# A change to a kernel

A Trainium2 kernel in raw Bass. Each change is traced through the code before it is run; then its result is given, and at the end why.

## The inputs

The reference program's inputs, by name, type and shape:

~~~text
x: float32 [6250, 256]
src: int32 [206250]
dst: int32 [206250]
L0_gnn_W: float32 [256, 256]
L0_gnn_att_src: float32 [8, 32]
L0_gnn_att_dst: float32 [8, 32]
L0_gnn_bias: float32 [256]
L0_gnn_ln_scale: float32 [256]
L0_gnn_ln_bias: float32 [256]
L0_ffn_router_w1: float32 [256, 128]
L0_ffn_router_b1: float32 [128]
L0_ffn_router_w2: float32 [128, 6]
L0_ffn_router_b2: float32 [6]
L0_ffn_expert_w1: float32 [6, 256, 256]
L0_ffn_expert_b1: float32 [6, 256]
L0_ffn_expert_w2: float32 [6, 256, 256]
L0_ffn_expert_b2: float32 [6, 256]
L0_ffn_expert_w3: float32 [6, 256, 256]
L0_ffn_expert_b3: float32 [6, 256]
~~~

## The kernel

This version passes the check below. Parts that the changes do not touch are left out, as marked.

~~~python
from contextlib import ExitStack
import concourse.bass as bass
from concourse import mybir
ALU = mybir.AluOpType
ACT = mybir.ActivationFunctionType
AX = mybir.AxisListType
F32 = mybir.dt.float32
I32 = mybir.dt.int32
U32 = mybir.dt.uint32
P = 128
N = 6250
NE = 206250
D = 256
H = 8
C = D // H
HC = C + 1
ROW = H * HC
NW = -(-N // P)
NPAD = NW * P
EPP = -(-NE // P)
IT = 4
IE = IT * P
GI = 4
GT = GI * IT
NG_MIN = -(-(NE // IE + NW) // GI)
TRIPS = -(-(NG_MIN - 3) // 3)
NG = 3 * TRIPS + 3
NI = NG * GI
LE = NI * IE
NX = 6
RH = 128
BIG = 1e30
SLOPE = 0.2
EPS = 1e-5
TG = 7
NTG = NW // TG
TOK = TG * P
HT = TOK // 2
class Links:
    def __init__(self, engine, sem):
        self.engine, self.sem, self.n, self.trip, self.per_trip = engine, sem, 0, None, 0
    def mark(self, ins):
        ins.then_inc(self.sem, 1)
        self.n += 1
        return self.n if self.trip is None else self.trip * self.per_trip + self.n
    def need(self, mark):
        self.engine.wait_ge(self.sem, mark)
    def link(self, ins):
        self.need(self.mark(ins))
    def enter(self, trip, per_trip):
        self.n -= per_trip
        self.trip, self.per_trip, self.start = trip, per_trip, self.n
    def leave(self, trips):
        assert self.n - self.start == self.per_trip, (self.n - self.start, self.per_trip)
        self.n += self.per_trip * trips
        self.trip = None
def at_least(engine, sem, value):
    if not (isinstance(value, int) and value <= 0):
        engine.wait_ge(sem, value)
def turn(trip, k):
    return 3 * trip + k, trip + k // 3, k % 3
def build(nc, io):
    with ExitStack() as ctx:
        def sb(name, shape, dt=F32):
            return ctx.enter_context(nc.sbuf_tensor(name, shape, dt))
        def ps(name, shape):
            return ctx.enter_context(nc.psum_tensor(name, shape, F32))
        def sem(name):
            return ctx.enter_context(nc.semaphore(name))
        x_d, src_d, dst_d = io["x"], io["src"], io["dst"]
        out_d = io["out"]
        rows_d = nc.dram_tensor("rows_d", (NPAD, ROW), F32).ap()
        adst_d = nc.dram_tensor("adst_d", (NPAD, H), F32).ap()
        xn_d = nc.dram_tensor("xn_d", (NPAD, D), F32).ap()
        sums_d = nc.dram_tensor("sums_d", (NI * P, ROW), F32).ap()
        arena = sb("arena", [P, 3 * GT * ROW])
        X = arena[:, 0:NW * D].rearrange("p (t d) -> p t d", t=NW)
        G = arena[:, :].rearrange("p (b t c) -> p b t c", b=3, t=GT)
        slot = lambda i, k: GI * k + i
        S = sb("S", [P, 3, GT, P])
        ST = sb("ST", [P, GT, P])
        ident = sb("ident", [P, P])
        ones = sb("ones", [P, P])
        lane = sb("lane", [P, P])
        lane_p = sb("lane_p", [P, 1])
        item_end = sb("item_end", [P, GT])
        winb = sb("winb", [P, NI])
        reset = sb("reset", [P, NI])
        table = sb("table", [1, NI, 2], I32)
        sums_idx = sb("sums_idx", [P, NW], U32)
        eps = sb("eps", [P, 1])
        last_i = sb("last_i", [P, 1], I32)
# ... lines 93 to 103 left out
        before = sb("before", [NW, NW])
# ... lines 105 to 138 left out
        F = sb("F", [GI * H, IE])
# ... lines 140 to 145 left out
        M = sb("M", [P, GI + 1, H])
        xm = sb("xm", [P, GI, H])
        R = sb("R", [P, 3, GI + 1, 2 * H])
# ... lines 149 to 153 left out
        scaled = sb("scaled", [P, ROW])
        acc = sb("acc", [P, 3, GI, ROW])
        b0 = ps("b0", [P, 512])
        b1 = ps("b1", [P, 512])
        b2 = ps("b2", [P, 512])
        b3 = ps("b3", [P, 512])
        b4 = ps("b4", [P, 512])
        b5 = ps("b5", [P, 512])
        b6 = ps("b6", [P, 512])
        b7 = ps("b7", [P, 512])
        idx_ps = b7[:, 0:3 * GT].rearrange("p (n t) -> p n t", n=3)
        mt_ps = b7[:, 64:64 + GI * (H + 1)].rearrange("p (i h) -> p i h", i=GI)
        ex_ps = b2[:, 0:GT * 2 * H].rearrange("p (t h) -> p t h", t=GT)
        s_const = sem("s_const")
        s_ld = sem("s_ld")
        s_apart = sem("s_apart")
        s_last = sem("s_last")
        s_w = sem("s_w")
        s_x = sem("s_x")
        s_v = sem("s_v")
        s_below = sem("s_below")
        s_rowcnt = sem("s_rowcnt")
        s_rowno = sem("s_rowno")
# ... lines 177 to 193 left out
        s_eld = [sem(f"s_eld{b}") for b in range(3)]
        s_nld = [sem(f"s_nld{b}") for b in range(3)]
        s_cast = sem("s_cast")
        s_rend = sem("s_rend")
        s_idxp = sem("s_idxp")
        s_gidx = sem("s_gidx")
        s_prep = sem("s_prep")
        s_gath = [sem(f"s_gath{b}") for b in range(3)]
        s_S = sem("s_S")
        s_stp = sem("s_stp")
        s_st = sem("s_st")
        s_sT = sem("s_sT")
        s_gap = sem("s_gap")
        s_scan = sem("s_scan")
        s_FP = sem("s_FP")
        s_Fe = sem("s_Fe")
        s_mt = sem("s_mt")
        s_R = sem("s_R")
        s_da = sem("s_da")
# ... lines 213 to 217 left out
        s_pm = sem("s_pm")
        s_acc = sem("s_acc")
        s_sums = [sem(f"s_sums{b}") for b in range(3)]
        def carve(space, at, *shape):
            n = 1
            for q in shape:
                n *= q
            names = " ".join("abcd"[:len(shape)])
            sizes = {"abcd"[i]: q for i, q in enumerate(shape[:-1])}
            return space[:, at:at + n].rearrange(f"p ({names}) -> p {names}", **sizes), at + n
# ... lines 228 to 242 left out
        EB = sb("EB", [P, 2, NX, 2])
        RB2 = sb("RB2", [P, NX])
        VEC = sb("VEC", [P, 3, D])
# ... lines 246 to 295 left out
        NLAY = 2 + NX * 8
        NCOMB = TG * (NX + 1)
        def apart(engine):
            engine.sem_inc(s_apart, 1)
        def rows_stored(engine):
            engine.wait_ge(s_hst[0], 48 * (NTG // 2 + 1))
            engine.wait_ge(s_hst[1], 48 * (NTG // 2))
# ... lines 303 to 305 left out
        def _(sp):
# ... lines 307 to 327 left out
            def store_rows(g, b):
                sp.wait_ge(s_hrow, TG * (g + 1))
                tiles = lambda dram: dram[bass.ds(g * TOK, TOK), :].rearrange("(t p) c -> p t c", p=P)
                sp.dma_start(tiles(rows_d), hrow[b][:, :, 0:ROW]).then_inc(s_hst[b], 16)
                sp.dma_start(tiles(adst_d), hrow[b][:, :, ROW:ROW + H]).then_inc(s_hst[b], 16)
                sp.dma_start(tiles(xn_d), xn_s[b][:, :, :]).then_inc(s_hst[b], 16)
            for g in range(3):
# ... lines 335 to 340 left out
            def load_edges(j, q, b):
                at_least(sp, s_cast, 2 * (j - 2))
                for i in range(GI):
                    start = sp.value_load(table[0:1, bass.ds(GI * j + i, 1), 0], min_val=0, max_val=LE - IE)
                    sp.dma_start(erow[IT * i:IT * i + IT, b, 0:P],
                                 src_d[bass.ds(start, IE)].rearrange("(k e) -> k e", k=IT)).then_inc(s_eld[b], 16)
                    d = dst_d[bass.ds(start + 1, IE + 1)]
                    sp.dma_start(erow[IT * i:IT * i + IT, b, P:2 * P + 1],
                                 bass.AP(d.tensor, d.offset, [[P, IT], [1, P + 1]])).then_inc(s_eld[b], 16)
                    sp.dma_start(hrep[H * i:H * i + H, b, :],
                                 dst_d[bass.ds(start, IE + 1)].partition_broadcast(H)).then_inc(s_eld[b], 16)
            def load_nodes(j, q, b):
                at_least(sp, s_ex, j - 2)
                for i in range(GI):
                    node = sp.value_load(table[0:1, bass.ds(GI * j + i, 1), 1], min_val=0, max_val=NPAD - P)
                    sp.dma_start(R[:, b, 1 + i, 0:H], adst_d[bass.ds(node, P), :]).then_inc(s_nld[b], 16)
# ... lines 357 to 364 left out
            load_nodes(*turn(NG // 3, -1))
            sp.wait_ge(s_pm, GI * NG)
            def load_node_group(g):
                at_least(sp, s_tp4, 4 * g)
                nodes = bass.ds(g * TOK, TOK)
                for n, dram in enumerate((x_d, xn_d)):
                    sp.dma_start(XL[:, n, :, :], dram[nodes, :].rearrange("(t p) d -> p t d", p=P)).then_inc(s_xl, 16)
            def store_nodes(g, b):
                sp.wait_ge(s_comb, NCOMB * (g + 1))
                sp.dma_start(out_d[bass.ds(g * TOK, TOK), :].rearrange("(t p) d -> p t d", p=P),
                             X1[:, b, :, :]).then_inc(s_out[b], 16)
# ... lines 376 to 391 left out
        def _(pool):
            iota = lambda o, pat, m: pool.iota(o, pattern=pat, base=0, channel_multiplier=m,
                                               allow_small_or_imprecise_dtypes=True)
            pool.memset(ident[:, :], 0.0).then_inc(s_ld, 1)
            pool.memset(diffm[:, :], 0.0).then_inc(s_ld, 1)
            pool.memset(before[:, :], 1.0).then_inc(s_ld, 1)
            pool.memset(tailc[:, :], 0.0).then_inc(s_ld, 1)
            pool.memset(item_end[:, :], 0.0).then_inc(s_ld, 1)
            pool.memset(ones[:, :], 1.0).then_inc(s_const, 1)
            pool.memset(eps[:, :], EPS).then_inc(s_const, 1)
            iota(thr[:, :], [[P, NW + 1]], 0).then_inc(s_const, 1)
            iota(thr_p[:, :], [[0, 1]], P).then_inc(s_const, 1)
# ... lines 404 to 407 left out
            iota(expert[:, :, :], [[0, TG], [1, NX]], 0).then_inc(s_const, 1)
            pool.memset(prob[:, :, :], -1.0).then_inc(s_const, 1)
            def select(m, pat, base, mult, op, fill):
                return pool.affine_select(out=m, in_=m, compare_op=op, fill=fill, base=base,
                                          pattern=pat, channel_multiplier=mult)
            pool.wait_ge(s_ld, 5)
            select(ident[:, :], [[-1, P]], 0, 1, ALU.not_equal, 1.0).then_inc(s_const, 1)
            select(before[:, :], [[1, NW]], 0, -1, ALU.is_gt, 0.0).then_inc(s_const, 1)
            select(tailc[:, :], [[0, 1]], -(NW - 1), 1, ALU.not_equal, 1e6).then_inc(s_const, 1)
            e = item_end[:, :].rearrange("p (i k) -> p i k", k=IT)
            select(e, [[0, GI], [1, IT]], -(IT - 1 + P - 1), 1, ALU.not_equal, 1.0).then_inc(s_const, 1)
            select(diffm[:, :], [[-1, NW]], 0, 1, ALU.not_equal, -1.0).then_inc(s_ld, 1)
            pool.wait_ge(s_ld, 6)
            select(diffm[:, :], [[-1, NW]], -1, 1, ALU.not_equal, 1.0).then_inc(s_const, 1)
            pool.wait_ge(s_rowno, 1)
            dst_pp = dst_d[0:P * EPP].rearrange("(p e) -> p e", p=P)
            pool.indirect_dma_start(found, None, dst_pp,
                                    bass.IndirectOffsetOnAxis(ap=rowno_u[:, 0:1], axis=0)).then_inc(s_row, 16)
            rows_stored(pool)
            def gather(j, q, b):
                pool.wait_ge(s_gidx, j + 1)
                at_least(pool, s_pm, GI * (j - 2))
                apart(pool)
                for t in range(GT):
                    pool.indirect_dma_start(G[:, b, slot(t // IT, t % IT), :], None, rows_d,
                                            bass.IndirectOffsetOnAxis(ap=gidx[:, b, t:t + 1], axis=0)
                                            ).then_inc(s_gath[b], 16)
            for k in range(3):
                gather(*turn(0, k))
            with pool.Fori(1, NG // 3) as trip:
                for k in range(3):
                    gather(*turn(trip, k))
            for b in range(3):
                pool.wait_ge(s_sums[b], 16 * (NG // 3))
            for g in range(NTG):
                at_least(pool, s_smfree, g)
                for t in range(TG):
                    pool.indirect_dma_start(SM[:, t, :], None, sums_d,
# ... lines 446 to 448 left out
        def _(dve):
# ... lines 450 to 465 left out
            v.link(dve.tensor_scalar(nit_i[:, 1:2], nit_i[:, 0:1], IE.bit_length() - 1, None,
                                     ALU.arith_shift_right))
            dve.tensor_scalar(nit[:, :], nit_i[:, 1:2], 1.0, None, ALU.max).then_inc(s_nit, 1)
            dve.wait_ge(s_i0, 1)
            v.link(dve.tensor_copy(i0[:, :], b2[0:NW, 0:1]))
# ... lines 471 to 477 left out
            v.link(dve.tensor_scalar(i1t[:, :], i1[:, :], float(NI), -1.0, ALU.min, ALU.add))
            dve.tensor_scalar(diagl[:, :], ident[0:NW, 0:NW], i1t[:, 0:1], None, ALU.mult).then_inc(s_diagl, 1)
            dve.wait_ge(s_lists, 1)
            v.link(dve.tensor_copy(winb[:, :], b3[:, 0:NI]))
            dve.tensor_copy(table[0:1, :, 1], winb[0:1, :])
            dve.scalar_tensor_tensor(out=table[0:1, :, 0], in0=iota_i[0:1, :], scalar=float(IE),
                                     in1=b4[0:1, 0:NI], op0=ALU.mult, op1=ALU.add).then_inc(s_items, 1)
            v.link(dve.memset(reset[:, 0:1], -BIG))
            v.link(dve.tensor_tensor(reset[:, 1:NI], winb[:, 1:NI], winb[:, 0:NI - 1], ALU.not_equal))
# ... lines 487 to 489 left out
            for c in range(2):
# ... lines 491 to 496 left out
                v.link(dve.tensor_copy(heads[:, :, C], wa[:, c, 0, :]))
                dve.tensor_copy(Wcat[:, c, ROW:ROW + H], wa[:, c, 1, :]).then_inc(s_wcat, 1)
            dve.wait_ge(s_x, 16 * NTG)
            def node_group(g, b, used):
                xg = X[:, bass.ds(g * TG, TG), :]
                for t in range(TG):
                    one = dve.bn_stats(stat[:, t, :], xg[:, t, :])
                v.link(one)
                apart(dve)
                for t in range(TG):
                    one = dve.bn_aggr(mv[:, b, t, :], stat[:, t, :])
                one.then_inc(s_var, 1)
                dve.wait_ge(s_sd, g + 1)
                v.link(dve.reciprocal(rs[:, b, :], sd[:, b, :]))
                at_least(dve, s_hst[b], 48 * used)
                for t in range(TG + 1):
                    if t < TG:
                        dve.tensor_scalar(xn_s[b][:, t, :], xg[:, t, :], mv[:, b, t, 0:1], rs[:, b, t:t + 1],
                                          ALU.subtract, ALU.mult).then_inc(s_xn, 1)
                    if t:
                        n = TG * g + t - 1
                        dve.wait_ge(s_xtp, n + 1)
                        at_least(dve, s_hp, n - 1)
                        odd = (b + t - 1) % 2
                        dve.tensor_copy(xnT[:, odd, :, :], (b0, b3)[odd][:, 0:D].rearrange("p (c e) -> p c e", c=2)
                                        ).then_inc(s_xt, 1)
            for g in range(3):
                node_group(g, g % 2, g // 2)
            with dve.Fori(1, NTG // 2) as trip:
                v.enter(trip, 4)
                for k in (1, 2):
                    node_group(2 * trip + k, k % 2, trip + k // 2)
                v.leave(NTG // 2 - 1)
            rows_stored(dve)
            v.link(dve.memset(acc[:, 2, GI - 1, :], 0.0))
            v.link(dve.memset(M[:, GI, :], -BIG))
            v.link(dve.memset(R[:, 2, GI, H:2 * H], 0.0))
            def prepare(j, q, b):
                dve.wait_ge(s_cast, 2 * (j + 1) - 1)
                dve.tensor_tensor(erend[:, :], erowf[:, P:2 * P], erowf[:, P + 1:2 * P + 1],
                                  ALU.not_equal).then_inc(s_rend, 1)
            def place(j, q, b):
                dve.wait_ge(s_idxp, j + 1)
                dve.tensor_copy(gidx[:, b, :], idx_ps[:, 0, :]).then_inc(s_gidx, 1)
                items = bass.ds(GI * j, GI)
                dve.tensor_tensor(dloc[:, b, :].rearrange("p (i k) -> p i k", k=IT),
                                         idx_ps[:, 1, :].rearrange("p (i k) -> p i k", k=IT),
                                         winb[:, items].unsqueeze(2).to_broadcast([P, GI, IT]), ALU.subtract)
                dve.tensor_tensor(isend[:, b, :], idx_ps[:, 2, :], item_end[:, :], ALU.max).then_inc(s_prep, 1)
            def one_hot(j, q, b):
                dve.wait_ge(s_prep, j + 1)
                at_least(dve, s_pm, GI * (j - 2))
                dve.tensor_tensor(S[:, b, :, :], dloc[:, b, :].unsqueeze(2).to_broadcast([P, GT, P]),
                                  lane[:, :].unsqueeze(1).to_broadcast([P, GT, P]), ALU.is_equal).then_inc(s_S, 1)
            def segment_gaps(j, q, b):
                dve.wait_ge(s_cast, 2 * (j + 1))
                dve.tensor_tensor(gap[:, :], hrepf[:, b, 0:IE], hrepf[:, b, 1:IE + 1], ALU.subtract).then_inc(s_gap, 1)
            def scan(j, q, b):
                dve.wait_ge(s_gap, j + 1)
                dve.wait_ge(s_sT, j + 1)
                dve.tensor_tensor_scan(F[:, :], gap[:, :], b0[0:GI * H, :], -BIG, ALU.add, ALU.max).then_inc(s_scan, 1)
            def ends(j, q, b):
                dve.wait_ge(s_FP, j + 1)
                dve.wait_ge(s_prep, j + 1)
                dve.tensor_tensor(Fe[:, :, 0:H].rearrange("p (i k) h -> p i k h", k=IT),
                                  b1[:, 0:GT * H].rearrange("p (k i h) -> p i k h", k=IT, i=GI),
                                  isend[:, b, :].rearrange("p (i k) -> p i k", k=IT).unsqueeze(3)
                                  .to_broadcast([P, GI, IT, H]), ALU.mult).then_inc(s_Fe, 1)
                dve.tensor_copy(Fe[:, :, H], isend[:, b, :]).then_inc(s_Fe, 1)
            def shifts(j, q, b, between=lambda n: None):
                dve.wait_ge(s_mt, j + 1)
                dve.wait_ge(s_nld[b], GI * 16 * (q + 1))
                one = v.mark(dve.tensor_scalar(t1[:, :], mt_ps[:, :, H], BIG, -BIG, ALU.mult, ALU.add))
                dve.tensor_copy(M[:, 0, :], M[:, GI, :])
                dve.tensor_copy(R[:, b, 0, H:2 * H], R[:, (b + 2) % 3, GI, H:2 * H])
                v.need(one)
                one = v.mark(dve.tensor_tensor(mi[:, :, :], mt_ps[:, :, 0:H],
                                               t1[:, :].unsqueeze(2).to_broadcast([P, GI, H]), ALU.add))
                for i in range(GI):
                    between(i)
                    v.need(one)
                    one = v.mark(dve.scalar_tensor_tensor(out=M[:, i + 1, :], in0=M[:, i, :],
                                                          scalar=reset[:, bass.ds(GI * j + i, 1)],
                                                          in1=mi[:, i, :], op0=ALU.add, op1=ALU.max))
                between(GI)
                v.need(one)
                one = v.mark(dve.tensor_tensor(xm[:, :, :], M[:, 1:GI + 1, :], R[:, b, 1:GI + 1, 0:H], ALU.add))
                between(GI + 1)
                v.need(one)
                dve.scalar_tensor_tensor(out=R[:, b, 1:GI + 1, H:2 * H], in0=xm[:, :, :], scalar=SLOPE,
                                         in1=xm[:, :, :], op0=ALU.mult, op1=ALU.max).then_inc(s_R, 1)
                between(GI + 2)
                dve.wait_ge(s_R, j + 1)
                one = v.mark(dve.tensor_tensor(da[:, :, :], R[:, b, 0:GI, H:2 * H], R[:, b, 1:GI + 1, H:2 * H],
                                               ALU.subtract))
                between(GI + 3)
                v.need(one)
                dve.tensor_tensor(da[:, :, :], da[:, :, :],
                                  reset[:, bass.ds(GI * j, GI)].unsqueeze(2).to_broadcast([P, GI, H]),
                                  ALU.add).then_inc(s_da, 1)
            def logits(j, q, b, between=lambda n: None):
                dve.wait_ge(s_ex, j + 1)
                a_src = G[:, b, :, :].rearrange("p t (h c) -> p t h c", h=H)[:, :, :, C]
                one = v.mark(dve.tensor_tensor(z[:, :, :], a_src, ex_ps[:, :, 0:H], ALU.add))
                between(0)
                v.need(one)
                one = v.mark(dve.scalar_tensor_tensor(out=lz[:, :, :], in0=z[:, :, :], scalar=SLOPE,
                                                      in1=z[:, :, :], op0=ALU.mult, op1=ALU.max))
                between(1)
                v.need(one)
                one = v.mark(dve.tensor_tensor(df[:, :, :], lz[:, :, :], ex_ps[:, :, H:2 * H], ALU.subtract))
                between(2)
                v.need(one)
                dve.tensor_scalar(df[:, :, :], df[:, :, :], 0.0, None, ALU.min).then_inc(s_df, 1)
            def message(j, q, b, i):
                dve.wait_ge(s_wt, j + 1)
                g = G[:, b, i:GT:GI, :].rearrange("p t (h c) -> p t h c", h=H)
                dve.tensor_tensor(g[:, :, :, 0:C], g[:, :, :, 0:C], g[:, :, :, C:HC].to_broadcast([P, IT, H, C]),
                                  ALU.mult).then_inc(s_msg, 1)
            def rescale(j, q, b, i):
                dve.wait_ge(s_alpha, j + 1)
                if i == 0:
                    at_least(dve, s_sums[b], 16 * q)
                at_least(dve, s_acc, GI * j + i)
                old = acc[:, (b + 2) % 3, GI - 1, :] if i == 0 else acc[:, b, i - 1, :]
                return v.mark(dve.tensor_tensor(scaled[:, :].rearrange("p (h c) -> p h c", h=H),
                                                old.rearrange("p (h c) -> p h c", h=H),
                                                alpha[:, b, i, :].unsqueeze(2).to_broadcast([P, H, HC]), ALU.mult))
            def add(j, q, b, i, one):
                v.need(one)
                dve.wait_ge(s_pm, GI * j + i + 1)
                dve.tensor_tensor(acc[:, b, i, :], scaled[:, :], (b3, b4)[i % 2][:, 0:ROW], ALU.add).then_inc(s_acc, 1)
            def accumulate(j, q, b, i):
                add(j, q, b, i, rescale(j, q, b, i))
            prepare(*turn(0, 0)); place(*turn(0, 0)); one_hot(*turn(0, 0))
            prepare(*turn(0, 1)); place(*turn(0, 1))
            def body(trip, k, back=True, prep=True, hot=True):
                now, ago = turn(trip, k), turn(trip, k - 1)
                if prep:
                    prepare(*turn(trip, k + 2))
                if back:
                    logits(*ago, lambda n: n == 0 and segment_gaps(*now))
                else:
                    segment_gaps(*now)
                scan(*now)
                if back:
                    message(*ago, 0)
                if prep:
                    place(*turn(trip, k + 2))
                ends(*now)
                marks = {}
                def old_sums(n):
                    if n % 2 == 0 and n // 2 < GI:
                        marks[n // 2] = rescale(*ago, n // 2)
                    elif n // 2 < GI:
                        add(*ago, n // 2, marks[n // 2])
                if back:
                    for i in range(1, GI):
                        message(*ago, i)
                    shifts(*now, old_sums)
                else:
                    shifts(*now)
                if hot:
                    one_hot(*turn(trip, k + 1))
            body(0, 0, back=False)
            for k in (1, 2, 3):
                body(0, k)
            with dve.Fori(1, TRIPS) as trip:
                v.enter(trip, 3 * (8 + 3 + 4))
                for k in (1, 2, 3):
                    body(trip, k)
                v.leave(TRIPS - 1)
            body(TRIPS, 1, prep=False)
            body(TRIPS, 2, prep=False, hot=False)
            logits(*turn(TRIPS, 2))
            for i in range(GI):
                message(*turn(TRIPS, 2), i)
            for i in range(GI):
                accumulate(*turn(TRIPS, 2), i)
            flat = lambda o: o.rearrange("p t d -> p (t d)")
            over_tiles = lambda n: VEC[:, n, :].unsqueeze(1).to_broadcast([P, TG, D])
            def attention_out(g, b):
                dve.wait_ge(s_sm, 16 * TG * (g + 1))
# ... lines 680 to 690 left out
            def statistics(b):
                for t in range(TG):
                    one = dve.bn_stats(st_s[:, t, :], X1[:, b, t, :])
                v.link(one)
                apart(dve)
                for t in range(TG):
                    one = dve.bn_aggr(st_m[:, t, :], st_s[:, t, :])
                return one
            def elu(g, b):
                dve.wait_ge(s_exp, g + 1)
                v.link(dve.scalar_tensor_tensor(out=flat(X1[:, b, :, :]), in0=flat(XL[:, 1, :, :]), scalar=-1.0,
                                                in1=flat(X1[:, b, :, :]), op0=ALU.add, op1=ALU.max))
                statistics(b).then_inc(s_var4, 1)
            def normalize(out, g, b, done):
                dve.wait_ge(s_sd4, done)
                v.link(dve.reciprocal(st_r[:, :], st_d[:, :]))
                for t in range(TG):
                    one = dve.tensor_scalar(out[:, t, :], X1[:, b, t, :], st_m[:, t, 0:1], st_r[:, t:t + 1],
                                            ALU.subtract, ALU.mult)
                return one
            def first_norm(g, b):
                v.link(normalize(X1[:, b, :, :], g, b, 2 * g + 1))
                v.link(dve.tensor_tensor(X1[:, b, :, :], X1[:, b, :, :], over_tiles(1), ALU.mult))
                v.link(dve.tensor_tensor(X1[:, b, :, :], X1[:, b, :, :], over_tiles(2), ALU.add))
                v.link(dve.tensor_tensor(X1[:, b, :, :], X1[:, b, :, :], XL[:, 0, :, :], ALU.add))
                statistics(b).then_inc(s_var4, 1)
            def second_norm(g, b):
                normalize(XL[:, 1, :, :], g, b, 2 * g + 2).then_inc(s_xn4, 1)
# ... lines 719 to 747 left out
            def expert_bias(g, b):
                dve.wait_ge(s_cT, g + 1)
                dve.tensor_copy(coefT[:, 0:4 * P], b6[0:NX, :]).then_inc(s_coefT, 1)
                dve.tensor_copy(coefT[:, 4 * P:TOK], b7[0:NX, 0:(TG - 4) * P]).then_inc(s_coefT, 1)
                for t in range(TG):
                    dve.wait_ge(s_eo, NCOMB * g + t + 1)
                    dve.tensor_tensor(X1[:, b, t, :], X1[:, b, t, :], eo_bank(b, t), ALU.add).then_inc(s_comb, 1)
            def combine(g, b, e):
                for t in range(TG):
                    n = TG * (e + 1) + t
                    dve.wait_ge(s_eo, NCOMB * g + n + 1)
                    dve.wait_ge(s_comb, NCOMB * g + n - TG + 1)
                    dve.scalar_tensor_tensor(out=X1[:, b, t, :], in0=eo_bank(b, n), scalar=coef[:, t, e:e + 1],
                                             in1=X1[:, b, t, :], op0=ALU.mult, op1=ALU.add).then_inc(s_comb, 1)
            def node_body(g, b, ahead=True):
                parts = (attention_out, elu, first_norm, second_norm)
                route(g, b)
                for e in range(-1, NX):
                    if e < 0:
                        expert_bias(g, b)
                    else:
                        combine(g, b, e)
                    if ahead and e + 1 < len(parts):
                        parts[e + 1](g + 1, 1 - b)
# ... lines 772 to 786 left out
        def _(act):
            def node_group(g, b, used):
                act.wait_ge(s_var, g + 1)
                nc.scalar.activation(sd[:, b, :], mv[:, b, :, 1], ACT.Sqrt, bias=eps[:, 0:1]).then_inc(s_sd, 1)
                at_least(act, s_hst[b], 48 * used)
                for t in range(TG):
                    act.wait_ge(s_hp, TG * g + t + 1)
                    nc.scalar.copy(hrow[b][:, t, :], (b1, b2)[(b + t) % 2][:, 0:ROW + H]).then_inc(s_hrow, 1)
            act.wait_ge(s_const, 15)
            for g in range(3):
                node_group(g, g % 2, g // 2)
            with act.Fori(1, NTG // 2) as trip:
                for k in (1, 2):
                    node_group(2 * trip + k, k % 2, trip + k // 2)
            rows_stored(act)
            def casts(j, q, b):
                act.wait_ge(s_eld[b], 3 * GI * 16 * (q + 1))
                at_least(act, s_idxp, j)
                nc.scalar.copy(erowf[:, 0:2 * P + 1], erow[:, b, :]).then_inc(s_cast, 1)
            def casts_by_head(j, q, b):
                nc.scalar.activation(hrepf[:, b, :], hrep[:, b, :], ACT.Copy, scale=BIG).then_inc(s_cast, 1)
            def st_copies(j, q, b):
                at_least(act, s_ex, j)
                for i in range(GI):
                    act.wait_ge(s_stp, GI * j + i + 1)
                    nc.scalar.copy(ST[:, IT * i:IT * i + IT, :].rearrange("p t e -> p (t e)"),
                                   (b5, b6)[i % 2][:, :]).then_inc(s_st, 1)
            def alphas(j, q, b):
                act.wait_ge(s_da, j + 1)
                nc.scalar.activation(alpha[:, b, :, :], da[:, :, :], ACT.Exp).then_inc(s_alpha, 1)
            def weights(j, q, b):
                act.wait_ge(s_df, j + 1)
                w = G[:, b, :, :].rearrange("p t (h c) -> p (t h) c", h=H)[:, :, C]
                nc.scalar.activation(w, df[:, :, :].rearrange("p t h -> p (t h)"), ACT.Exp).then_inc(s_wt, 1)
            def store_sums(j, q, b):
                act.wait_ge(s_acc, GI * (j + 1))
                act.dma_start(sums_d[bass.ds(GI * P * j, GI * P), :].rearrange("(i p) c -> p i c", p=P),
                              acc[:, b, :, :]).then_inc(s_sums[b], 16)
            for k in range(2):
                casts(*turn(0, k))
                casts_by_head(*turn(0, k))
            def body(trip, k, back=True, prep=True):
                if prep:
                    casts(*turn(trip, k + 2))
                if back:
                    weights(*turn(trip, k - 1))
                if prep:
                    casts_by_head(*turn(trip, k + 2))
                st_copies(*turn(trip, k))
                alphas(*turn(trip, k))
                if back:
                    store_sums(*turn(trip, k - 1))
            body(0, 0, back=False)
            for k in (1, 2, 3):
                body(0, k)
            with act.Fori(1, TRIPS) as trip:
                for k in (1, 2, 3):
                    body(trip, k)
            body(TRIPS, 1, prep=False)
            body(TRIPS, 2, prep=False)
            weights(*turn(TRIPS, 2))
            store_sums(*turn(TRIPS, 2))
            act.sem_inc(s_bank, 4)
            act.wait_ge(s_ew, 16 * 23)
            def negative_exp(g):
                act.wait_ge(s_neg, g + 1)
                nc.scalar.activation(XL[:, 1, :, :], XL[:, 1, :, :], ACT.Exp).then_inc(s_exp, 1)
            def deviation(done):
                act.wait_ge(s_var4, done)
                nc.scalar.activation(st_d[:, :], st_m[:, :, 1], ACT.Sqrt, bias=eps[:, 0:1]).then_inc(s_sd4, 1)
            def transposed(g, b):
                blocks = XT[:, b, :, :].rearrange("p c (t e) -> p (c t) e", e=P)
                for r in range(4):
                    n = min(4, 2 * TG - 4 * r)
                    act.wait_ge(s_tp4, 4 * g + r + 1)
                    nc.scalar.copy(blocks[:, 4 * r:4 * r + n, :], (b6, b7)[r % 2][:, 0:n * P]
                                   .rearrange("p (t e) -> p t e", e=P)).then_inc(s_xt4, 1)
            def layer(g, b, n, out, bias):
                act.wait_ge(s_lay, NLAY * g + n + 1)
                nc.scalar.activation(out, lay_bank(b, n), ACT.Relu, bias=bias).then_inc(s_bank, 1)
            def router(g, b):
                for hf in range(2):
                    layer(g, b, hf, rhT[:, hf * HT:(hf + 1) * HT], RB1[:, 0:1])
                act.wait_ge(s_lsub, g + 1)
                nc.scalar.activation(lgs[:, :, :], lgs[:, :, :], ACT.Exp).then_inc(s_lexp, 1)
                act.wait_ge(s_tdif, g + 1)
                nc.scalar.activation(tex[:, :], tdif[:, :], ACT.Exp).then_inc(s_tex, 1)
            def hidden(g, b, e, lay):
                out = (h1T, h2T)[lay]
                for m in range(2):
                    for hf in range(2):
                        layer(g, b, 2 + 8 * e + 4 * lay + 2 * m + hf, out[:, m, hf * HT:(hf + 1) * HT],
                              EB[:, lay, e, m:m + 1])
            def node_body(g, b, ahead=True):
                router(g, b)
                for e in range(NX):
# ... lines 883 to 901 left out
        def _(pe):
            pe.wait_ge(s_const, 15)
            pe.wait_ge(s_below, 1)
            pe.matmul(b0[0:NW + 1, 0:1], below[:, :], ones[:, 0:1], start=True, stop=True).then_inc(s_rowcnt, 1)
            pe.wait_ge(s_wst, 1)
            pe.matmul(b1[0:NW, 0:1], diffm[:, :], wst[:, :], start=True, stop=True).then_inc(s_wcnt, 1)
            pe.wait_ge(s_nit, 1)
            pe.matmul(b2[0:NW, 0:1], before[:, :], nit[:, :], start=True, stop=True).then_inc(s_i0, 1)
            pe.wait_ge(s_diagl, 1)
            pe.matmul(b3[:, 0:NI], w128[:, :], oneh[:, :], start=True, stop=True)
            pe.matmul(b4[0:1, 0:NI], dcol[:, :], oneh[:, :], start=True, stop=True)
            pe.matmul(b5[:, 0:NW], ones[0:NW, :], diagl[:, :], start=True, stop=True).then_inc(s_lists, 1)
            def node_group(g, b):
                for t in range(TG + 1):
                    if t < TG:
                        n, odd = TG * g + t, (b + t) % 2
                        pe.wait_ge(s_xn, n + 1)
                        at_least(pe, s_xt, n - 1)
                        for c in range(2):
                            one = pe.transpose((b0, b3)[odd][:, c * P:(c + 1) * P],
                                               xn_s[b][:, t, c * P:(c + 1) * P], ident[:, :])
                        one.then_inc(s_xtp, 1)
                    if t:
                        n, odd = TG * g + t - 1, (b + t - 1) % 2
                        pe.wait_ge(s_xt, n + 1)
                        at_least(pe, s_hrow, n - 1)
                        for c in range(2):
                            one = pe.matmul((b1, b2)[odd][:, 0:ROW + H], xnT[:, odd, c, :], Wcat[:, c, :],
                                            start=(c == 0), stop=(c == 1))
                        one.then_inc(s_hp, 1)
# ... lines 932 to 938 left out
            def prepare(j, q, b):
                pe.wait_ge(s_cast, 2 * (j + 1) - 1)
                at_least(pe, s_prep, j)
                pe.wait_ge(s_rend, j + 1)
                apart(pe)
                for n, o in ((0, erowf[:, 0:P]), (1, erowf[:, P:2 * P]), (2, erend[:, :])):
                    last_ = pe.transpose(idx_ps[:, n, :], o, ident[0:GT, 0:GT])
                last_.then_inc(s_idxp, 1)
            def transpose_one_hot(j, q, b):
                pe.wait_ge(s_S, j + 1)
                for i in range(GI):
                    at_least(pe, s_st, GI * j + i - 1)
                    for k in range(IT):
                        last_ = pe.transpose((b5, b6)[i % 2][:, k * P:(k + 1) * P], S[:, b, IT * i + k, :], ident[:, :])
                    last_.then_inc(s_stp, 1)
            def a_src_rows(j, q, b):
                pe.wait_ge(s_gath[b], GT * 16 * (q + 1))
                at_least(pe, s_scan, j)
                a_src = G[:, b, :, :].rearrange("p t (h c) -> p (t h) c", h=H)[:, :, C]
                for k in range(IT):
                    last_ = pe.transpose(b0[0:GI * H, k * P:(k + 1) * P],
                                         a_src[:, k * GI * H:(k + 1) * GI * H], ident[:, :])
                last_.then_inc(s_sT, 1)
            def maxima_back(j, q, b):
                pe.wait_ge(s_scan, j + 1)
                at_least(pe, s_Fe, 2 * j)
                apart(pe)
                for k in range(IT):
                    last_ = pe.transpose(b1[:, k * GI * H:(k + 1) * GI * H], F[:, k * P:(k + 1) * P],
                                         ident[0:GI * H, 0:GI * H])
                last_.then_inc(s_FP, 1)
            def node_maxima(j, q, b):
                pe.wait_ge(s_Fe, 2 * (j + 1))
                at_least(pe, s_R, j)
                for i in range(GI):
                    for k in range(IT):
                        last_ = pe.matmul(mt_ps[:, i, :], S[:, b, IT * i + k, :], Fe[:, IT * i + k, :],
                                          start=(k == 0), stop=(k == IT - 1))
                last_.then_inc(s_mt, 1)
            def expand(j, q, b):
                pe.wait_ge(s_st, GI * (j + 1))
                pe.wait_ge(s_R, j + 1)
                at_least(pe, s_df, j)
                for t in range(GT):
                    last_ = pe.matmul(ex_ps[:, slot(t // IT, t % IT), :], ST[:, t, :], R[:, b, 1 + t // IT, :], start=True, stop=True)
                last_.then_inc(s_ex, 1)
            def sum_item(j, q, b, i):
                pe.wait_ge(s_msg, GI * j + i + 1)
                at_least(pe, s_acc, GI * j + max(i - 1, 0))
                for k in range(IT):
                    last_ = pe.matmul((b3, b4)[i % 2][:, 0:ROW], S[:, b, IT * i + k, :], G[:, b, slot(i, k), :],
                                      start=(k == 0), stop=(k == IT - 1))
                last_.then_inc(s_pm, 1)
            prepare(*turn(0, 0))
            prepare(*turn(0, 1))
            def body(trip, k, back=True, prep=True):
                now, ago = turn(trip, k), turn(trip, k - 1)
                a_src_rows(*now)
                if prep:
                    prepare(*turn(trip, k + 2))
                transpose_one_hot(*now)
                maxima_back(*now)
                if back:
                    sum_item(*ago, 0)
                node_maxima(*now)
                if back:
                    for i in range(1, GI):
                        sum_item(*ago, i)
                expand(*now)
            body(0, 0, back=False)
            for k in (1, 2, 3):
                body(0, k)
            with pe.Fori(1, TRIPS) as trip:
                for k in (1, 2, 3):
                    body(trip, k)
            body(TRIPS, 1, prep=False)
            body(TRIPS, 2, prep=False)
            for i in range(GI):
                sum_item(*turn(TRIPS, 2), i)
            pe.wait_ge(s_ew, 16 * 23)
            pe.wait_ge(s_acc, GI * NG)
            def transposes(g, b):
                pe.wait_ge(s_xn4, g + 1)
                for r in range(4):
                    at_least(pe, s_xt4, 4 * g + r - 1)
                    for n in range(4 * r, min(4 * r + 4, 2 * TG)):
                        c, t = n // TG, n % TG
                        one = pe.transpose((b6, b7)[r % 2][:, (n % 4) * P:(n % 4 + 1) * P],
                                           XL[:, 1, t, c * P:(c + 1) * P], ident[:, :])
                    one.then_inc(s_tp4, 1)
            def layer(g, b, n, weights, x, hf):
                pe.wait_ge(s_bank, NLAY * g + n + 1)
                for c in range(2):
                    one = pe.matmul(lay_bank(b, n), weights(c), x[:, c, hf * HT:(hf + 1) * HT],
                                    start=(c == 0), stop=(c == 1))
                one.then_inc(s_lay, 1)
            def router(g, b):
                pe.wait_ge(s_xt4, 4 * (g + 1))
                for hf in range(2):
                    layer(g, b, hf, lambda c: RW1[:, c, :], XT[:, b, :, :], hf)
                pe.wait_ge(s_bank, NLAY * g + 2 + 4)
                for t in range(TG):
                    one = pe.matmul(lg_ps[:, t, :], rhT[:, t * P:(t + 1) * P], RW2[:, :], start=True, stop=True)
                one.then_inc(s_lg, 1)
# ... lines 1043 to 1050 left out
            def to_add(g, b, n, pairs):
                at_least(pe, s_comb, NCOMB * g + max(n - 1, 0))
                for k, (l, r) in enumerate(pairs):
                    one = pe.matmul(eo_bank(b, n), l, r, start=(k == 0), stop=(k == len(pairs) - 1))
                one.then_inc(s_eo, 1)
# ... lines 1056 to 1063 left out
            def expert_out(g, b, e):
                pe.wait_ge(s_bank, NLAY * g + 2 + 8 * (e + 1) + 4)
                for t in range(TG):
                    to_add(g, b, TG * (e + 1) + t,
                           [(h2T[:, c, t * P:(t + 1) * P], EW3[:, e, c, :]) for c in range(2)])
            def node_body(g, b, ahead=True):
                router(g, b)
                hidden(g, b, 0, 0)
# ... lines 1072 to 1087 left out
_IN = {'W': 'L0_gnn_W', 'att_src': 'L0_gnn_att_src', 'att_dst': 'L0_gnn_att_dst', 'bias': 'L0_gnn_bias',
# ... lines 1089 to 1092 left out
def kernel(**inputs):
# ... lines 1094 to 1107 left out
    io = {name: nc.dram_tensor(f"in_{name}", a.shape, mybir.dt.from_np(a.dtype), kind="ExternalInput").ap()
          for name, a in given.items()}
    io['out'] = nc.dram_tensor("out_x", (N, D), F32, kind="ExternalOutput").ap()
# ... lines 1111 to 1114 left out
~~~

## The check

Each version is built for the chip and then run in the instruction-level simulator with its race detector on. The run must end, and the outputs must be finite and agree with the reference within bounds. A version can fail by a data race, a semaphore race, a deadlock, NaN or inf, wrong values, a read of memory that it has not written, or a refusal by the build. The simulator fills memory that was never written with NaN and refuses most reads of bytes that still belong to an earlier tile.

## Change 1, to the kernel above

~~~diff
--- before.py
+++ after.py
@@ -5,6 +5,7 @@
 ACT = mybir.ActivationFunctionType
 AX = mybir.AxisListType
 F32 = mybir.dt.float32
+BF16 = mybir.dt.bfloat16
 I32 = mybir.dt.int32
 U32 = mybir.dt.uint32
 P = 128
@@ -22,6 +23,7 @@
 IE = IT * P
 GI = 4
 GT = GI * IT
+HG = GT // 2
 NG_MIN = -(-(NE // IE + NW) // GI)
 TRIPS = -(-(NG_MIN - 3) // 3)
 NG = 3 * TRIPS + 3
@@ -79,7 +81,9 @@
         slot = lambda i, k: GI * k + i
         S = sb("S", [P, 3, GT, P])
         ST = sb("ST", [P, GT, P])
+        S16 = sb("S16", [P, GT, P], BF16)
         ident = sb("ident", [P, P])
+        ident16 = sb("ident16", [P, P], BF16)
         ones = sb("ones", [P, P])
         lane = sb("lane", [P, P])
         lane_p = sb("lane_p", [P, 1])
@@ -164,6 +168,9 @@
         idx_ps = b7[:, 0:3 * GT].rearrange("p (n t) -> p n t", n=3)
         mt_ps = b7[:, 64:64 + GI * (H + 1)].rearrange("p (i h) -> p i h", i=GI)
         ex_ps = b2[:, 0:GT * 2 * H].rearrange("p (t h) -> p t h", t=GT)
+        back_ps = b2[:, GT * 2 * H:GT * 3 * H]
+        st_ps = [b[:, :].bitcast(BF16) for b in (b5, b6)]
+        sum_bank = lambda j, b, i: (b1, b3, b4)[(GI * b + i) % 3][:, 0:ROW]
         s_const = sem("s_const")
         s_ld = sem("s_ld")
         s_apart = sem("s_apart")
@@ -200,6 +207,7 @@
         s_prep = sem("s_prep")
         s_gath = [sem(f"s_gath{b}") for b in range(3)]
         s_S = sem("s_S")
+        s_S16 = sem("s_S16")
         s_stp = sem("s_stp")
         s_st = sem("s_st")
         s_sT = sem("s_sT")
@@ -426,9 +434,10 @@
             rows_stored(pool)
             def gather(j, q, b):
                 pool.wait_ge(s_gidx, j + 1)
-                at_least(pool, s_pm, GI * (j - 2))
-                apart(pool)
                 for t in range(GT):
+                    if t % IT == 0:
+                        at_least(pool, s_pm, GI * (j - 3) + t // IT + 1)
+                        apart(pool)
                     pool.indirect_dma_start(G[:, b, slot(t // IT, t % IT), :], None, rows_d,
                                             bass.IndirectOffsetOnAxis(ap=gidx[:, b, t:t + 1], axis=0)
                                             ).then_inc(s_gath[b], 16)
@@ -528,6 +537,7 @@
                     node_group(2 * trip + k, k % 2, trip + k // 2)
                 v.leave(NTG // 2 - 1)
             rows_stored(dve)
+            dve.tensor_copy(ident16[:, :], ident[:, :]).then_inc(s_S16, 1)
             v.link(dve.memset(acc[:, 2, GI - 1, :], 0.0))
             v.link(dve.memset(M[:, GI, :], -BIG))
             v.link(dve.memset(R[:, 2, GI, H:2 * H], 0.0))
@@ -559,7 +569,7 @@
                 dve.wait_ge(s_FP, j + 1)
                 dve.wait_ge(s_prep, j + 1)
                 dve.tensor_tensor(Fe[:, :, 0:H].rearrange("p (i k) h -> p i k h", k=IT),
-                                  b1[:, 0:GT * H].rearrange("p (k i h) -> p i k h", k=IT, i=GI),
+                                  back_ps.rearrange("p (k i h) -> p i k h", k=IT, i=GI),
                                   isend[:, b, :].rearrange("p (i k) -> p i k", k=IT).unsqueeze(3)
                                   .to_broadcast([P, GI, IT, H]), ALU.mult).then_inc(s_Fe, 1)
                 dve.tensor_copy(Fe[:, :, H], isend[:, b, :]).then_inc(s_Fe, 1)
@@ -625,39 +635,39 @@
             def add(j, q, b, i, one):
                 v.need(one)
                 dve.wait_ge(s_pm, GI * j + i + 1)
-                dve.tensor_tensor(acc[:, b, i, :], scaled[:, :], (b3, b4)[i % 2][:, 0:ROW], ALU.add).then_inc(s_acc, 1)
+                dve.tensor_tensor(acc[:, b, i, :], scaled[:, :], sum_bank(j, b, i), ALU.add).then_inc(s_acc, 1)
             def accumulate(j, q, b, i):
                 add(j, q, b, i, rescale(j, q, b, i))
             prepare(*turn(0, 0)); place(*turn(0, 0)); one_hot(*turn(0, 0))
             prepare(*turn(0, 1)); place(*turn(0, 1))
-            def body(trip, k, back=True, prep=True, hot=True):
-                now, ago = turn(trip, k), turn(trip, k - 1)
+            def body(trip, k, back=True, prep=True, ahead=True):
+                now, ago, following = turn(trip, k), turn(trip, k - 1), turn(trip, k + 1)
+                ends(*now)
                 if prep:
                     prepare(*turn(trip, k + 2))
+                if ahead:
+                    one_hot(*following)
                 if back:
-                    logits(*ago, lambda n: n == 0 and segment_gaps(*now))
-                else:
-                    segment_gaps(*now)
-                scan(*now)
-                if back:
+                    logits(*ago)
                     message(*ago, 0)
                 if prep:
                     place(*turn(trip, k + 2))
-                ends(*now)
-                marks = {}
-                def old_sums(n):
-                    if n % 2 == 0 and n // 2 < GI:
-                        marks[n // 2] = rescale(*ago, n // 2)
-                    elif n // 2 < GI:
-                        add(*ago, n // 2, marks[n // 2])
                 if back:
                     for i in range(1, GI):
                         message(*ago, i)
-                    shifts(*now, old_sums)
-                else:
-                    shifts(*now)
-                if hot:
-                    one_hot(*turn(trip, k + 1))
+                if ahead:
+                    segment_gaps(*following)
+                marks = {}
+                def old_sums(n):
+                    if n == 2 * GI - 1 and ahead:
+                        scan(*following)
+                    if back and n % 2 == 0:
+                        marks[n // 2] = rescale(*ago, n // 2)
+                    elif back:
+                        add(*ago, n // 2, marks[n // 2])
+                shifts(*now, old_sums)
+            segment_gaps(*turn(0, 0))
+            scan(*turn(0, 0))
             body(0, 0, back=False)
             for k in (1, 2, 3):
                 body(0, k)
@@ -667,7 +677,7 @@
                     body(trip, k)
                 v.leave(TRIPS - 1)
             body(TRIPS, 1, prep=False)
-            body(TRIPS, 2, prep=False, hot=False)
+            body(TRIPS, 2, prep=False, ahead=False)
             logits(*turn(TRIPS, 2))
             for i in range(GI):
                 message(*turn(TRIPS, 2), i)
@@ -807,10 +817,14 @@
                 nc.scalar.activation(hrepf[:, b, :], hrep[:, b, :], ACT.Copy, scale=BIG).then_inc(s_cast, 1)
             def st_copies(j, q, b):
                 at_least(act, s_ex, j)
-                for i in range(GI):
-                    act.wait_ge(s_stp, GI * j + i + 1)
-                    nc.scalar.copy(ST[:, IT * i:IT * i + IT, :].rearrange("p t e -> p (t e)"),
-                                   (b5, b6)[i % 2][:, :]).then_inc(s_st, 1)
+                for half in range(2):
+                    act.wait_ge(s_stp, 2 * j + half + 1)
+                    nc.scalar.copy(ST[:, HG * half:HG * (half + 1), :].rearrange("p t e -> p (t e)"),
+                                   st_ps[half]).then_inc(s_st, 1)
+            def one_hot_16(j, q, b):
+                act.wait_ge(s_S, j + 1)
+                at_least(act, s_stp, 2 * j)
+                nc.scalar.copy(S16[:, :, :], S[:, b, :, :]).then_inc(s_S16, 1)
             def alphas(j, q, b):
                 act.wait_ge(s_da, j + 1)
                 nc.scalar.activation(alpha[:, b, :, :], da[:, :, :], ACT.Exp).then_inc(s_alpha, 1)
@@ -825,7 +839,8 @@
             for k in range(2):
                 casts(*turn(0, k))
                 casts_by_head(*turn(0, k))
-            def body(trip, k, back=True, prep=True):
+            one_hot_16(*turn(0, 0))
+            def body(trip, k, back=True, prep=True, ahead=True):
                 if prep:
                     casts(*turn(trip, k + 2))
                 if back:
@@ -833,6 +848,8 @@
                 if prep:
                     casts_by_head(*turn(trip, k + 2))
                 st_copies(*turn(trip, k))
+                if ahead:
+                    one_hot_16(*turn(trip, k + 1))
                 alphas(*turn(trip, k))
                 if back:
                     store_sums(*turn(trip, k - 1))
@@ -843,7 +860,7 @@
                 for k in (1, 2, 3):
                     body(trip, k)
             body(TRIPS, 1, prep=False)
-            body(TRIPS, 2, prep=False)
+            body(TRIPS, 2, prep=False, ahead=False)
             weights(*turn(TRIPS, 2))
             store_sums(*turn(TRIPS, 2))
             act.sem_inc(s_bank, 4)
@@ -945,11 +962,12 @@
                     last_ = pe.transpose(idx_ps[:, n, :], o, ident[0:GT, 0:GT])
                 last_.then_inc(s_idxp, 1)
             def transpose_one_hot(j, q, b):
-                pe.wait_ge(s_S, j + 1)
-                for i in range(GI):
-                    at_least(pe, s_st, GI * j + i - 1)
-                    for k in range(IT):
-                        last_ = pe.transpose((b5, b6)[i % 2][:, k * P:(k + 1) * P], S[:, b, IT * i + k, :], ident[:, :])
+                pe.wait_ge(s_S16, j + 2)
+                at_least(pe, s_st, 2 * j)
+                for half in range(2):
+                    for t in range(HG):
+                        last_ = pe.transpose(st_ps[half][:, t * P:(t + 1) * P], S16[:, HG * half + t, :],
+                                             ident16[:, :])
                     last_.then_inc(s_stp, 1)
             def a_src_rows(j, q, b):
                 pe.wait_ge(s_gath[b], GT * 16 * (q + 1))
@@ -964,7 +982,7 @@
                 at_least(pe, s_Fe, 2 * j)
                 apart(pe)
                 for k in range(IT):
-                    last_ = pe.transpose(b1[:, k * GI * H:(k + 1) * GI * H], F[:, k * P:(k + 1) * P],
+                    last_ = pe.transpose(back_ps[:, k * GI * H:(k + 1) * GI * H], F[:, k * P:(k + 1) * P],
                                          ident[0:GI * H, 0:GI * H])
                 last_.then_inc(s_FP, 1)
             def node_maxima(j, q, b):
@@ -976,7 +994,7 @@
                                           start=(k == 0), stop=(k == IT - 1))
                 last_.then_inc(s_mt, 1)
             def expand(j, q, b):
-                pe.wait_ge(s_st, GI * (j + 1))
+                pe.wait_ge(s_st, 2 * (j + 1))
                 pe.wait_ge(s_R, j + 1)
                 at_least(pe, s_df, j)
                 for t in range(GT):
@@ -984,27 +1002,30 @@
                 last_.then_inc(s_ex, 1)
             def sum_item(j, q, b, i):
                 pe.wait_ge(s_msg, GI * j + i + 1)
-                at_least(pe, s_acc, GI * j + max(i - 1, 0))
+                at_least(pe, s_acc, GI * j + i - 2)
                 for k in range(IT):
-                    last_ = pe.matmul((b3, b4)[i % 2][:, 0:ROW], S[:, b, IT * i + k, :], G[:, b, slot(i, k), :],
+                    last_ = pe.matmul(sum_bank(j, b, i), S[:, b, IT * i + k, :], G[:, b, slot(i, k), :],
                                       start=(k == 0), stop=(k == IT - 1))
                 last_.then_inc(s_pm, 1)
             prepare(*turn(0, 0))
             prepare(*turn(0, 1))
-            def body(trip, k, back=True, prep=True):
+            a_src_rows(*turn(0, 0))
+            def body(trip, k, back=True, prep=True, ahead=True):
                 now, ago = turn(trip, k), turn(trip, k - 1)
-                a_src_rows(*now)
+                maxima_back(*now)
+                if back:
+                    expand(*ago)
+                node_maxima(*now)
                 if prep:
                     prepare(*turn(trip, k + 2))
                 transpose_one_hot(*now)
-                maxima_back(*now)
                 if back:
-                    sum_item(*ago, 0)
-                node_maxima(*now)
+                    for i in range(GI - 1):
+                        sum_item(*ago, i)
+                if ahead:
+                    a_src_rows(*turn(trip, k + 1))
                 if back:
-                    for i in range(1, GI):
-                        sum_item(*ago, i)
-                expand(*now)
+                    sum_item(*ago, GI - 1)
             body(0, 0, back=False)
             for k in (1, 2, 3):
                 body(0, k)
@@ -1012,7 +1033,8 @@
                 for k in (1, 2, 3):
                     body(trip, k)
             body(TRIPS, 1, prep=False)
-            body(TRIPS, 2, prep=False)
+            body(TRIPS, 2, prep=False, ahead=False)
+            expand(*turn(TRIPS, 2))
             for i in range(GI):
                 sum_item(*turn(TRIPS, 2), i)
             pe.wait_ge(s_ew, 16 * 23)
~~~

### Trace

1. Diff, hunk by hunk.
- Constants and buffers: `BF16`, `HG = 8`, `S16` (4096 bytes per partition), `ident16` (256 bytes).
- PSUM: `back_ps` is b2 columns 256..383; `st_ps` views b5 and b6 as 1024 bf16 each; `sum_bank` rotates b1, b3, b4. New semaphore `s_S16`.
- `gather`: waits `s_pm` per item instead of per group.
- DVE: writes `ident16`; `ends` reads `back_ps`; `add` reads `sum_bank`; the body is reordered, with scan, gaps and one_hot one turn ahead.
- ACT: two copies for ST, new `one_hot_16`.
- PE: bf16 transposes, `maxima_back` into b2, `expand` one body late, `a_src_rows` one body early, `sum_item` with three banks.

2. New operands. `S16` and `ident16` are bf16 and the transpose output view is bf16; the Trainium skill's PSUM page says that transposes write the input dtype uncast. Each output is 128 elements, unit step, starting at a multiple of 256 bytes, so the page's two-slot pairing falls on aligned words. One half fills 8 × 256 = 2048 bytes, exactly a bank. ScalarE reads bf16 from PSUM at element alignment, which is legal. 0/1 values survive bf16.

3. `s_S16` counts: one from `ident16` on DVE, one per `one_hot_16`. `pe.wait_ge(s_S16, j + 2)` at j=0 needs 2. Could ACT alone supply 2? `one_hot_16` of turn 1 waits `at_least(act, s_stp, 2 * j)` = 2, which only the transposes of turn 0 supply. So 2 means both, and later values likewise. S16 is single: its rewrite for j+1 waits for both halves of j. Closed.

4. `ST`. The transposes of j wait `s_st` ≥ 2j, so b5 and b6 have been read. `st_copies` of j waits `s_ex` ≥ j, hence `expand(j-1)` is over before ST is overwritten. `expand(j)` waits `s_st` ≥ 2(j+1). Units agree at 2 per turn.

5. Sum banks. Item n = 4j+i; since 4j mod 3 equals 4b mod 3, the bank is n mod 3. Reuse needs the add of n-3, count n-2; the line is `at_least(pe, s_acc, GI * j + i - 2)`. For n=3 the value is 1. Closed. b1 no longer has `maxima_back` in it.

6. Gather. Turn j=3, item 0 waits `s_pm` ≥ 1, item 3 waits ≥ 4. The slots are `GI * k + i`, the same that `sum_item(0, i)` reads. Other accesses to that item's slots (`a_src_rows`, logits, weights, message i) precede `s_msg`, on which the sum waits. The next `s_gath[b]` increments follow a sum that PE issued after meeting the old `s_gath[b]` wait, so that wait is not blurred.

7. Deadlock, middle turn j. DVE: `ends(j)` needs `maxima_back(j)`, which needs `scan(j)`, from `shifts(j-1)`. Then `prepare(j+2)` needs `casts(j+2)`, first in ACT body j. `logits(j-1)` needs `expand(j-1)`, second in PE body j, whose waits are `s_st` 2j, `s_R` j and `s_df` j-1: all from body j-1 or earlier. `place(j+2)` needs PE `prepare(j+2)`, after `node_maxima(j)`, which needs `ends(j)`. No cycle.
In `shifts(j)`, n=7 runs `scan(j+1)` before the add of item 3. PE issues `a_src_rows(j+1)` before `sum_item(j-1, 3)`; items 0..2 need at most `s_acc` 4(j-1). Item 3 needs 4(j-1)+1, from n=1. No cycle. Turn 0 with `back=False` does only the scan; the last turn, `ahead=False`, skips it, and trailing `expand` and `logits` match. The SP loop is left out in part; its printed functions wait on `s_cast` and `s_ex` values that arrive in earlier bodies.

8. Link counts. Per turn: shifts 8, logits 3, rescale 4, unchanged against `3 * (8 + 3 + 4)`.

9. Single buffers. `F` is rewritten by `scan(j+1)` after DVE met `s_FP` j+1 in `ends(j)`. `gap` is rewritten after `scan(j)`; `s_gap` covers the read after it. `da` is rewritten after the `s_alpha` j wait in rescale. `S[b]` waits `at_least(dve, s_pm, GI * (j - 2))`. `b0` waits `s_scan`. All closed.

10. b7 holds `idx_ps` and `mt_ps`. PE writes `mt_ps(j)`, then `idx_ps(j+2)`. DVE reads `idx_ps` in `place(j+2)`, then `mt_ps` in `shifts(j)`. PE's next b7 write, `node_maxima(j+1)`, waits `s_Fe` 2(j+2), after `shifts(j)` on DVE. So the two views never meet in time, at bank granularity.

11. b2 now also has two tenants: `ex_ps` in columns 0..255 and `back_ps` in 256..383. Is `logits(j-2)` finished with b2 when `maxima_back(j)` writes it? That write waits `s_scan` j+1, issued after `logits(j-2)` and after messages that needed its `s_df`. Ordered.

12. The other direction: `ends(j)` reads `back_ps` once `s_FP` reaches j+1. PE's next instructions after `maxima_back(j)` are `expand(j-1)`, writing `ex_ps` in the same bank and all four quadrants. Which wait puts them after that read? Take j=1. `expand(0)` waits `s_st` ≥ 2 (ACT copies of turn 0), `s_R` ≥ 1 (in `shifts(0)`, before `scan(1)`), and `s_df` ≥ 0, skipped. None comes from `ends(1)`, which increments `s_Fe`. The first PE wait on `s_Fe` 4 is in `node_maxima(1)`, after `expand(0)`.
So when `maxima_back(1)` completes, DVE starts its `tensor_tensor` on b2 columns 256..383 while PE may run sixteen matmuls into b2 columns 0..255. A late `st_copies(0)` could delay `expand`, but nothing ties that to `ends(1)`. The pattern repeats for every j ≥ 1.

13. The Trainium skill's PSUM page states that a TensorE write and a VectorE read of one bank and quadrant at once raise `PSUM_COLLISION`, disjoint columns included. Before the change `ends` read b1, which `expand` never touched. The bytes are disjoint, so only a byte-granular detector would miss this; the check counts a PSUM bank conflict.

14. Space: 4352 bytes more per partition; the total cannot be formed from the printed lines.

15. Weighing. Semaphore values, buffers and operands close. The one open place is b2: `expand(ago)` is unordered with `ends(now)`, first at turn 1, well before any output is formed. The forecast is a PSUM bank conflict between PE and DVE; the remaining doubt is whether disjoint columns of a bank are reported.

Verdict before the run: it fails with a data race (chance of passing: 27 in 100).

### Result

The version failed with a data race.

~~~text
PsumBankConflict: PSUM bank conflict (core 0): DVE READ(b2) and the earlier PE WRITE(b2) both use PSUM bank 2, partitions 0-31, and nothing orders them: the earlier instruction is PE instruction #269 and engine DVE is only synchronized with PE instructions through #259.
Prior Instruction I-6958 :  PE Matmult out=[dt.float32@b2_set+96:[[512, 128], [1, 16]]] in=[dt.float32@R_set+48:[[240, 128], [1, 16]], dt.float32@ST_set+1152:[[2048, 128], [1, 128]]] start_tensor_calc=True stop_tensor_calc=True tile_size=(128, 128) tile_position=(0, 0) 
Current Instruction I-2713 : DVE TensorTensor wait:S[s_prep]>=2 out=[dt.float32@Fe_set:[[144, 128], [9, 16], [1, 8]]] in=[dt.float32@b2_set+256:[[512, 128], [8, 4], [32, 4], [1, 8]], dt.float32@isend_set+16:[[48, 128], [1, 16], [0, 8]]] op=AluOpType.mult  update:S[s_Fe]++1
~~~

## Trying a fix

Step 12 found it: PE #269 is `expand(0)` at t=9 (`ST` offset 1152, `R` 48, b2 96). The DVE read is `ends(1)` (b2 256, `isend` 16, `s_prep` 2). The read must precede `expand(*ago)`; `node_maxima(*now)` already waits for it.

~~~diff
--- before.py
+++ after.py
@@ -1014,7 +1014,7 @@
                 now, ago = turn(trip, k), turn(trip, k - 1)
                 maxima_back(*now)
+                node_maxima(*now)
                 if back:
                     expand(*ago)
-                node_maxima(*now)
                 if prep:
                     prepare(*turn(trip, k + 2))
~~~

`node_maxima(j)` waits `s_Fe` 2(j+1), so both parts of `ends(j)` are over before `expand(j-1)` writes b2. No count changes, and the trailing `expand` keeps its reachable waits. `ends(j)` precedes `logits(j-1)` on DVE, so the new order makes no cycle; the b7 order is unchanged. The doubt left is a later fault hidden by this early stop, in the unprinted SP loop or the node phase. Chance of passing: 87 in 100.

The patched version passed the check.

The run confirms that the printed order passes the check; the patched version was not run on a chip. The patch cures the fault and keeps the change's other parts. It gives up issuing `expand(*ago)` while `ends(*now)` still reads b2, and that overlap was the fault itself. The sentence "The read must precede `expand(*ago)`" is too strict: the read and those writes must only be ordered, either way round. With `expand(*ago)` placed before `maxima_back(*now)`, the wait of `ends(*now)` on `s_FP` would put the read after the writes, because PE completes its matmuls in issue order. Moving `back_ps` to a bank free at that time would also do. The first of these was not run. A wait on `s_Fe` inside `expand` would need an exception for the trailing call.

## Why change 1 failed

The deciding rule, in the message and on the Trainium skill's PSUM page, is per bank and quadrant, so disjoint columns do not help. Before the change `ends` read b1, which `expand` never wrote, and `expand(*now)` stood last in the PE body, after `node_maxima`. By that page, overlap on trn2 raises `PSUM_COLLISION` and corrupts reads, so a chip run in which the two overlap can end with error status 1004 and wrong data in the read (not run).

The trace in hindsight. The forecast was right. Steps 12 and 13 decided it: the first named the pair and the waits that fail to order it, the second gave the bank rule, and both hold on a recount. Step 7 rested partly on the left-out SP loop and said so. The result settles the doubt in step 15 and bears out step 13's claim about the check, which the printed check does not state: disjoint columns of one bank are reported. The pass of the patched version supports the other closures in the simulator only.

To carry over. When a change moves a PSUM result into another bank and also reorders the matmuls, list every access by an engine other than the reader's to the same bank and quadrant around the read. Find for each an order that makes it complete before the read starts or start after the read completes, directly or through other waits, even where columns are disjoint.
